# A change to a kernel

A Trainium2 kernel in Tile. Each change is traced through the code before it is run; then its result is given, and at the end why.

## The inputs

From the reference program:

~~~python
kernel_name = 'mk_recurrent_d1_jaxref_r8_1856e0'
~~~

The reference program's inputs, by name, type and shape:

~~~text
L0_attn_x: float32 [2, 1024, 512]
L0_attn_w_qkv: float32 [1536, 512]
L0_attn_b_qkv: float32 [1536]
L0_attn_w_out: float32 [512, 512]
L0_attn_b_out: float32 [512]
L0_ffn_w_gate: float32 [8, 170, 64]
L0_ffn_w_up: float32 [8, 170, 64]
L0_ffn_w_down: float32 [8, 64, 170]
~~~

## The kernel

This version passes the check below. Lines that stand in the diff are not repeated here, as marked.

~~~python
from contextlib import ExitStack
import numpy as np
import concourse.bass as bass
import concourse.tile as tile
from concourse import mybir
from concourse.masks import make_identity
from concourse._compat import with_exitstack
F32 = mybir.dt.float32
F32R = mybir.dt.float32r
BF16 = mybir.dt.bfloat16
AF = mybir.ActivationFunctionType
# ... lines 12 to 17 stand in the diff
H, HD = 32, 16
NG = H // 4
KD = D // P
C8, H8 = D // 8, 170
HID = 8 * H8
NM = (HID + P - 1) // P
# ... lines 24 to 29 stand in the diff
    for i in range(1, 8):
        s[0, i, i] = 1.0
        s[i, 0, i] = 1.0
        s[i, i, 0] = -1.0
    for a, b, c in _TRIPLES:
        for x, y, z in ((a, b, c), (b, c, a), (c, a, b)):
            s[x, y, z] = 1.0
            s[y, x, z] = -1.0
    terms = {}
    for (j, i, k), sign in s.items():
        assert (i, k) not in terms
        terms[i, k] = (j, sign)
    assert len(terms) == 64
    return terms
TERMS = octonion_terms()
@with_exitstack
def kernel_body(
    ctx: ExitStack,
    tc: tile.TileContext,
    x: bass.AP,
    wqk: bass.AP,
    wv: bass.AP,
    wo: bass.AP,
    bqk: bass.AP,
    bv: bass.AP,
    bo: bass.AP,
    wg: bass.AP,
    wu: bass.AP,
    wd: bass.AP,
    cmask: bass.AP,
    calibi: bass.AP,
    conehot: bass.AP,
    csel: bass.AP,
    out: bass.AP,
):
    nc = tc.nc
# ... lines 66 to 82 stand in the diff
            n = copies[0] % 4
            copies[0] += 1
            if n == 1:
                nc.scalar.mul(dst, src, sign)
            elif n == 3:
                nc.gpsimd.tensor_scalar_mul(dst, src, sign)
            else:
                nc.vector.tensor_scalar_mul(dst, src, sign)
        with tc.tile_pool(name="prep", bufs=2) as prep, tc.tile_pool(
            name="xin", bufs=6
        ) as xin, tc.tile_pool(name="nat", bufs=1) as natp, tc.tile_pool(
            name="ps_tr", bufs=3, space=PSUM
        ) as ps_tr, tc.tile_pool(name="ps_sum", bufs=2, space=PSUM) as ps_sum:
            def load_weight(src, name):
                w = prep.tile([P, HID], F32, tag="w", name=f"w_{name}", bufs=3)
                nc.scalar.dma_start(out=w[0:64, :], in_=src)
                nc.scalar.dma_start(out=w[64:128, :], in_=src)
                return w
            def ternary(w, name):
                part = prep.tile([64, 1], F32, tag="part", name=f"part_{name}")
                nc.vector.tensor_reduce(
                    part, w[0:64, :], AX.X, ALU.add, apply_absolute_value=True
                )
                tot = ps_sum.tile([P, 1], F32, tag="tot", name=f"tot_{name}")
                nc.tensor.matmul(tot, lhsT=ones, rhs=part, start=True, stop=True)
                sc = scale[name]
                n = 1.0 / (64 * HID)
                nc.vector.tensor_scalar_mul(sc[:, 0:1], tot, n)
                nc.vector.tensor_scalar_mul(sc[:, 1:2], sc[:, 0:1], 0.5)
                nc.vector.tensor_scalar_mul(sc[:, 2:3], sc[:, 0:1], -0.5)
                q = prep.tile([P, HID], F32, tag="q", name=f"q_{name}")
                nc.vector.tensor_scalar(q, w, sc[:, 2:3], None, ALU.is_lt)
                nc.vector.scalar_tensor_tensor(w, w, sc[:, 1:2], q, ALU.is_gt, ALU.subtract)
            def expand_in(w, m):
                for kt in range(KD):
                    for k in range(8):
                        for r in range(2):
                            j, sign = TERMS[2 * kt + r, k]
                            signed_copy(
                                m[r * 64 : (r + 1) * 64, kt, k * H8 : (k + 1) * H8],
                                w[r * 64 : (r + 1) * 64, j * H8 : (j + 1) * H8],
                                sign,
                            )
            def expand_down(w):
                nat = natp.tile([P, 4, HID], F32, name="nat")
                for kp in range(4):
                    for r in range(2):
                        for i in range(8):
                            j, sign = TERMS[i, 2 * kp + r]
                            signed_copy(
                                nat[r * 64 : (r + 1) * 64, kp, i * H8 : (i + 1) * H8],
                                w[r * 64 : (r + 1) * 64, j * H8 : (j + 1) * H8],
                                sign,
                            )
                for mt in range(NM):
                    fs = min(P, HID - mt * P)
                    pt = ps_tr.tile([P, 512], F32, tag="tr", name=f"ptd_{mt}")
                    for kp in range(4):
                        nc.tensor.transpose(
                            pt[:fs, kp * P : (kp + 1) * P],
                            nat[:, kp, mt * P : mt * P + fs],
                            ident,
                        )
                    nc.scalar.copy(md[:fs, mt, :], pt[:fs, :])
            def layer_norm(t):
                xt = xin.tile([P, D], F32, tag="xt", name=f"xt_{t}")
                nc.sync.dma_start(out=xt, in_=x[t * P : (t + 1) * P, :])
                st = prep.tile([P, 6], F32, tag="st", name=f"st_{t}")
                nc.vector.bn_stats(st, xt)
                mv = prep.tile([P, 2], F32, tag="mv", name=f"mv_{t}")
                nc.vector.bn_aggr(mv, st)
                sd = prep.tile([P, 1], F32, tag="sd", name=f"sd_{t}")
                nc.scalar.activation(sd, mv[:, 1:2], AF.Sqrt, bias=eps)
                rs = prep.tile([P, 1], F32, tag="rs", name=f"rs_{t}")
                nc.vector.reciprocal(rs, sd)
                xn = xin.tile([P, D], F32, tag="xn", name=f"xn_{t}", bufs=3)
                nc.vector.tensor_scalar(xn, xt, mv[:, 0:1], rs, ALU.subtract, ALU.mult)
                pt = ps_tr.tile([P, KD, P], F32, tag="tr", name=f"ptx_{t}")
# ... lines 161 to 166 stand in the diff
            for t in range(4):
                layer_norm(t)
            ternary(wgt, "g")
            ternary(wut, "u")
            expand_in(wgt, mg)
            expand_in(wut, mu)
            for t in range(4, NT // P):
                layer_norm(t)
            ternary(wdt, "d")
            expand_down(wdt)
        with tc.tile_pool(name="xs", bufs=2) as xs, tc.tile_pool(
            name="hid", bufs=3
        ) as hid, tc.tile_pool(name="ps_g", bufs=2, space=PSUM) as ps_g, tc.tile_pool(
            name="ps_u", bufs=2, space=PSUM
        ) as ps_u, tc.tile_pool(name="ps_d", bufs=1, space=PSUM) as ps_d:
            NB = NT // 512
            halves, downs = {}, {}
            def split(tb):
                src = xnT[:, :, tb * 512 : (tb + 1) * 512]
                xh = xs.tile([P, KD, 512], F32R, tag="xh", name=f"xh_{tb}")
                xl = xs.tile([P, KD, 512], F32R, tag="xl", name=f"xl_{tb}")
                nc.gpsimd.tensor_copy(xh, src)
                nc.vector.tensor_tensor(xl, src, xh, ALU.subtract)
                halves[tb] = (xh, xl)
            def gate_up(tb, mt):
                fs = min(P, HID - mt * P)
                rows = slice(mt * P, mt * P + fs)
                pg = ps_g.tile([P, 512], F32, tag="pg", name=f"pg_{tb}_{mt}")
                pu = ps_u.tile([P, 512], F32, tag="pu", name=f"pu_{tb}_{mt}")
                for ps, m in ((pg, mg), (pu, mu)):
                    for kt in range(KD):
                        for n, part in enumerate(halves[tb]):
                            nc.tensor.matmul(
                                ps[:fs, :],
                                lhsT=m[:, kt, rows],
                                rhs=part[:, kt, :],
                                start=(kt == 0 and n == 0),
                                stop=(kt == KD - 1 and n == 1),
                            )
                sg = hid.tile([P, 512], F32, tag="sg", name=f"sg_{tb}_{mt}")
                nc.scalar.activation(sg[:fs, :], pg[:fs, :], AF.Silu, scale=scale["g"][:fs, 0:1])
                h = hid.tile([P, 512], F32, tag="h", name=f"h_{tb}_{mt}")
                nc.vector.scalar_tensor_tensor(
                    h[:fs, :], pu[:fs, :], scale["u"][:fs, 0:1], sg[:fs, :], ALU.mult, ALU.mult
                )
                hh = hid.tile([P, 512], F32R, tag="hh", name=f"hh_{tb}_{mt}")
                hl = hid.tile([P, 512], F32R, tag="hl", name=f"hl_{tb}_{mt}")
                nc.scalar.copy(hh[:fs, :], h[:fs, :])
                nc.gpsimd.tensor_tensor(hl[:fs, :], h[:fs, :], hh[:fs, :], ALU.subtract)
                downs[tb, mt] = (hh, hl)
            def down(tb, mt):
                fs = min(P, HID - mt * P)
                if mt == 0:
                    downs[tb] = [
                        ps_d.tile([P, 512], F32, tag=f"pd{st}", name=f"pd_{tb}_{st}")
                        for st in range(4)
                    ]
                parts = downs.pop((tb, mt))
                for st, pd in enumerate(downs[tb]):
                    for n, part in enumerate(parts):
                        nc.tensor.matmul(
                            pd,
                            lhsT=part[:fs, st * P : (st + 1) * P],
                            rhs=md[:fs, mt, :],
                            start=(mt == 0 and n == 0),
                            stop=(mt == NM - 1 and n == 1),
# ... lines 233 to 241 stand in the diff
                if mt == 4 and tb + 1 < NB:
                    split(tb + 1)
                gate_up(tb, mt)
                if n:
# ... lines 246 to 280 stand in the diff
    nc.scalar.dma_start(out=wo_sb, in_=wo.rearrange("(k p) n -> p k n", p=P))
    ident16 = aw.tile([P, P], BF16, name="ident16")
    make_identity(nc, ident16)
    mask16 = aw.tile([P, P], BF16, name="mask16")
    nc.gpsimd.memset(mask16, 0.0)
    nc.gpsimd.affine_select(
        out=mask16,
        in_=mask16,
        pattern=[[1, P]],
        compare_op=ALU.is_ge,
        fill=-BIG,
# ... lines 292 to 310 stand in the diff
                    ps[:, 0:256],
                    lhsT=xnT[:, c, b * S + kt * P : b * S + (kt + 1) * P],
                    rhs=wv_sb[:, c, hh * 256 : (hh + 1) * 256],
                    start=(c == 0),
# ... lines 315 to 522 stand in the diff
    pos = np.arange(1 - S, 1, dtype=np.float32)
    alibi = np.float32(4.0) * (slopes[:, None] * pos[None, :])
    onehot = np.zeros((H, NG, P), np.float32)
    for h in range(H):
        onehot[h, h // 4, 32 * (h % 4) + ROW_A] = 1.0
    mask = np.where(
        np.arange(512)[None, :] - 384 > np.arange(P)[:, None], np.float32(-BIG), np.float32(0.0)
    ).astype(np.float32)
    sel = np.zeros((P, 2, 4, HD), np.float32)
    for i in range(4):
        sel[32 * i + HD, 0, i, :] = 1.0
        for d in range(HD):
            sel[32 * i + d, 1, i, d] = 1.0
    return {
        "cmask": mask,
        "calibi": alibi.astype(np.float32),
        "conehot": onehot.reshape(H, NG * P),
        "csel": sel.reshape(P, 128),
    }
def _layout(i):
    a = {k: np.asarray(v) for k, v in i.items()}
    w, bias = a["L0_attn_w_qkv"], a["L0_attn_b_qkv"]
    wqk = np.zeros((NG, P, KD, 2, 4, 32), w.dtype)
    wqk[..., :HD] = w[: 2 * D].reshape(2, NG, 4, HD, KD, P).transpose(1, 5, 4, 0, 2, 3)
    bqk = np.zeros((4, 32, 2, NG), bias.dtype)
    bqk[:, :HD] = bias[: 2 * D].reshape(2, NG, 4, HD).transpose(2, 3, 0, 1)
    bqk[:, ROW_A, 0, :] = 1.0
    bqk[:, ROW_M, 1, :] = -1.0
    return {
        "x": a["L0_attn_x"].reshape(NT, D),
        "wqk": wqk.reshape(NG, P, KD * 2 * P),
        "wv": w[2 * D :].T,
        "wo": a["L0_attn_w_out"].T,
        "bqk": bqk.reshape(P, 2 * NG),
        "bv": bias[2 * D :],
        "bo": a["L0_attn_b_out"],
        "wg": a["L0_ffn_w_gate"].transpose(2, 0, 1).reshape(C8, HID),
        "wu": a["L0_ffn_w_up"].transpose(2, 0, 1).reshape(C8, HID),
        "wd": a["L0_ffn_w_down"].transpose(1, 0, 2).reshape(C8, HID),
        **_constants(),
    }
def kernel(**inputs):
    import concourse.bacc as bacc
    from concourse.bass_utils import run_bass_kernel_spmd as run
    nc = bacc.Bacc("TRN2", target_bir_lowering=False, num_devices=1)
    arrays, args = {}, []
    for name, v in _layout(inputs).items():
        v = np.ascontiguousarray(v)
        arrays[f"in_{name}_dram"] = v
        args.append(
            nc.dram_tensor(
                f"in_{name}_dram", v.shape, mybir.dt.from_np(v.dtype), kind="ExternalInput"
            ).ap()
        )
    args.append(nc.dram_tensor("out_0_dram", (NT, D), F32, kind="ExternalOutput").ap())
    with tile.TileContext(nc) as tc:
        kernel_body(tc, *args)
    r = run(nc, [arrays], core_ids=[0])
    return r.results[0]["out_0_dram"].reshape(B, S, D)
~~~

## The check

Each version is built for the chip and then run in the instruction-level simulator with its race detector on. The run must end, and the outputs must be finite and agree with the reference within bounds. A version can fail by a data race, a semaphore race, a deadlock, NaN or inf, wrong values, a read of memory that it has not written, or a refusal by the build. The simulator fills memory that was never written with NaN and refuses most reads of bytes that still belong to an earlier tile. Tile gives a tile its slot at its first write; tiles of one tag take their slots in the order in which the code first writes them, while other ready work may be reordered; a deadlock over slots is found when the kernel is built.

## Change 1, to the kernel above

~~~diff
--- before.py
+++ after.py
@@ -12,6 +12,7 @@
 ALU = mybir.AluOpType
 AX = mybir.AxisListType
 PSUM = bass.MemoryType.PSUM
+DRAM = bass.MemoryType.DRAM
 P = 128
 B, S, D = 2, 1024, 512
 NT = B * S
@@ -24,6 +25,7 @@
 EPS = 1e-5
 BIG = 1e30
 ROW_M, ROW_A = 16, 17
+NR = 68
 _TRIPLES = [(1, 2, 3), (1, 4, 5), (1, 7, 6), (2, 4, 6), (2, 5, 7), (3, 4, 7), (3, 6, 5)]
 def octonion_terms():
     s = {(0, 0, 0): 1.0}
@@ -66,17 +68,18 @@
     const = ctx.enter_context(tc.tile_pool(name="const", bufs=1))
     ident = const.tile([P, P], F32, name="ident")
     make_identity(nc, ident)
-    ones = const.tile([64, P], F32, name="ones")
-    nc.gpsimd.memset(ones, 1.0)
     eps = const.tile([P, 1], F32, name="eps")
     nc.gpsimd.memset(eps, EPS)
     xnT = const.tile([P, KD, NT], F32, name="xnT")
-    gate = const.tile([P, NT // P, D], F32, name="gate")
+    dram = ctx.enter_context(tc.tile_pool(name="dram", bufs=1, space=DRAM))
+    gate = dram.tile([NT // P, P, D], F32, name="gate")
     with ExitStack() as ff:
         wpool = ff.enter_context(tc.tile_pool(name="ffw", bufs=1))
         mg = wpool.tile([P, KD, HID], F32R, name="mg")
         mu = wpool.tile([P, KD, HID], F32R, name="mu")
         md = wpool.tile([P, NM, D], F32R, name="md")
+        ones = wpool.tile([64, P], F32, name="ones")
+        nc.gpsimd.memset(ones, 1.0)
         scale = {n: wpool.tile([P, 3], F32, name=f"sc_{n}") for n in "gud"}
         copies = [0]
         def signed_copy(dst, src, sign):
@@ -161,6 +164,14 @@
                 for c in range(KD):
                     nc.tensor.transpose(pt[:, c, :], xn[:, c * P : (c + 1) * P], ident)
                 nc.scalar.copy(xnT[:, :, t * P : (t + 1) * P], pt)
+            al_dram = dram.tile([2, H, S], F32, name="al_dram")
+            al = natp.tile([H, S], F32, tag="al", name="al")
+            nc.scalar.dma_start(out=al, in_=calibi)
+            al2 = natp.tile([H, 2, S], F32R, tag="al2", name="al2")
+            nc.vector.tensor_copy(al2[:, 0, :], al)
+            nc.vector.tensor_tensor(al2[:, 1, :], al, al2[:, 0, :].bitcast(F32), ALU.subtract)
+            for n in range(2):
+                nc.sync.dma_start(out=al_dram[n], in_=al2[:, n, :].bitcast(F32))
             wgt = load_weight(wg, "g")
             wut = load_weight(wu, "u")
             wdt = load_weight(wd, "d")
@@ -233,9 +244,9 @@
                         )
                 if mt == NM - 1:
                     for st, pd in enumerate(downs[tb]):
-                        nc.scalar.activation(
-                            gate[:, tb * 4 + st, :], pd, AF.Silu, scale=scale["d"][:, 0:1]
-                        )
+                        ga = hid.tile([P, 512], F32, tag="ga", name=f"ga_{tb}_{st}", bufs=2)
+                        nc.scalar.activation(ga, pd, AF.Silu, scale=scale["d"][:, 0:1])
+                        nc.sync.dma_start(out=gate[tb * 4 + st], in_=ga)
             split(0)
             work = [(tb, mt) for tb in range(NB) for mt in range(NM)]
             for n, (tb, mt) in enumerate(work):
@@ -246,35 +257,53 @@
                     down(*work[n - 1])
             down(*work[-1])
     aw = ctx.enter_context(tc.tile_pool(name="aw", bufs=1))
-    wqp = ctx.enter_context(tc.tile_pool(name="wqp", bufs=2))
-    qkp = ctx.enter_context(tc.tile_pool(name="qkp", bufs=2))
+    wqp = ctx.enter_context(tc.tile_pool(name="wqp", bufs=1))
+    stg = ctx.enter_context(tc.tile_pool(name="stg", bufs=2))
     vp = ctx.enter_context(tc.tile_pool(name="vp", bufs=2))
-    pp = ctx.enter_context(tc.tile_pool(name="pp", bufs=7))
-    op = ctx.enter_context(tc.tile_pool(name="op", bufs=1))
+    pp = ctx.enter_context(tc.tile_pool(name="pp", bufs=2))
+    op = ctx.enter_context(tc.tile_pool(name="op", bufs=2))
     wk = ctx.enter_context(tc.tile_pool(name="wk", bufs=2))
-    ps_s = ctx.enter_context(tc.tile_pool(name="ps_s", bufs=4, space=PSUM))
-    ps_o = ctx.enter_context(tc.tile_pool(name="ps_o", bufs=2, space=PSUM))
+    spill = ctx.enter_context(tc.tile_pool(name="spill", bufs=2, space=DRAM))
+    ps_e = ctx.enter_context(tc.tile_pool(name="ps_e", bufs=3, space=PSUM))
+    ps_x = ctx.enter_context(tc.tile_pool(name="ps_x", bufs=2, space=PSUM))
+    ps_o = ctx.enter_context(tc.tile_pool(name="ps_o", bufs=1, space=PSUM))
     ps_m = ctx.enter_context(tc.tile_pool(name="ps_m", bufs=2, space=PSUM))
-    wq_tiles = {}
-    def load_wq(b, g):
-        t = wqp.tile([P, KD, 2 * P], F32, tag="wq", name=f"wq_{b}_{g}")
-        nc.sync.dma_start(out=t, in_=wqk[g].rearrange("p (k c) -> p k c", k=KD))
-        wq_tiles[b, g] = t
+    NP = NG // 2
+    VC = HD + 1
+    wq_raw, wq_tiles = {}, {}
+    def load_wq(gp):
+        t = wqp.tile([P, 2, KD, 2, 4, 32], F32, tag="wqr", name=f"wqr_{gp[0]}_{gp[1]}")
+        for n in range(2):
+            nc.sync.dma_start(
+                out=t[:, n].rearrange("p k w h e -> p (k w h e)"), in_=wqk[2 * gp[1] + n]
+            )
+        wq_raw[gp] = t
+    def compact_wq(gp):
+        t = wq_raw.pop(gp)
+        w = wqp.tile([P, KD, 2, P], F32, tag="wq", name=f"wq_{gp[0]}_{gp[1]}")
+        for n in range(2):
+            for k in range(KD):
+                nc.gpsimd.tensor_copy(
+                    w[:, k, :, n * 64 : (n + 1) * 64].rearrange("p w (h d) -> p w h d", d=HD),
+                    t[:, n, k, :, :, 0:HD],
+                )
+        wq_tiles[gp] = w
     wv_sb = aw.tile([P, KD, D], F32, name="wv_sb")
     nc.scalar.dma_start(out=wv_sb, in_=wv.rearrange("(k p) n -> p k n", p=P))
-    bqk_sb = aw.tile([P, 2 * NG], F32, name="bqk_sb")
-    nc.sync.dma_start(out=bqk_sb, in_=bqk)
+    load_wq((0, 0))
+    bqk_sb = aw.tile([P, 2, NP], F32, name="bqk_sb")
+    for n in range(2):
+        for i in range(4):
+            nc.scalar.dma_start(
+                out=bqk_sb[n * 64 + i * HD : n * 64 + (i + 1) * HD, :, :],
+                in_=bqk[i * 32 : i * 32 + HD, :].rearrange(
+                    "d (w g n) -> d w g n", w=2, n=2
+                )[:, :, :, n],
+            )
     bv_sb = aw.tile([P, D], F32, name="bv_sb")
     nc.sync.dma_start(out=bv_sb, in_=bv.partition_broadcast(P))
-    load_wq(0, 0)
-    alibi = aw.tile([H, S], F32, name="alibi")
-    nc.scalar.dma_start(out=alibi, in_=calibi)
-    onehot = aw.tile([H, NG * P], F32, name="onehot")
-    nc.scalar.dma_start(out=onehot, in_=conehot)
     mask = aw.tile([P, 512], F32, name="mask")
     nc.scalar.dma_start(out=mask, in_=cmask)
-    sel = aw.tile([P, 128], F32, name="sel")
-    nc.scalar.dma_start(out=sel, in_=csel)
     bo_sb = aw.tile([P, D], F32, name="bo_sb")
     nc.sync.dma_start(out=bo_sb, in_=bo.partition_broadcast(P))
     wo_sb = aw.tile([P, KD, D], F32, name="wo_sb")
@@ -292,19 +321,22 @@
         base=0,
         channel_multiplier=-1,
     )
-    rowmax = []
+    q_stack, k_stack = [], []
     for n in range(2):
-        t = aw.tile([P, 4, P], F32, name=f"rowmax{n}")
-        nc.gpsimd.memset(t, 0.0)
-        rowmax.append(t)
-    v_tiles, qk_tiles, o_tiles = {}, {}, {}
+        q = aw.tile([P, 4, S], F32R, name=f"q_stack{n}")
+        nc.gpsimd.memset(q[64:66].bitcast(F32), 1.0)
+        q_stack.append(q)
+        k = aw.tile([P, 4, S], F32R, name=f"k_stack{n}")
+        nc.gpsimd.memset(k[64:68].bitcast(F32), -1.0)
+        k_stack.append(k)
+    v_tiles, o_tiles, parts = {}, {}, {}
     def v_steps(b, hh):
-        v = vp.tile([P, 8, 16, 32], F32, tag="v", name=f"v_{b}_{hh}")
-        v_tiles[b, hh] = v
         def clear():
-            nc.gpsimd.memset(v, 0.0)
-            nc.gpsimd.memset(v[:, :, :, HD : HD + 1], 1.0)
+            v = vp.tile([P, 8, 16 * VC + 16], F32, tag="v", name=f"v_{b}_{hh}")
+            v_tiles[b, hh] = v
+            nc.gpsimd.memset(v, 1.0)
         def project(kt):
+            v = v_tiles[b, hh]
             ps = ps_m.tile([P, 512], F32, tag="m", name=f"pv_{b}_{hh}_{kt}")
             for c in range(KD):
                 nc.tensor.matmul(
@@ -315,208 +347,294 @@
                     stop=(c == KD - 1),
                 )
             nc.vector.tensor_tensor(
-                v[:, kt, :, 0:HD],
+                v[:, kt, 0 : 16 * VC].rearrange("p (h e) -> p h e", e=VC)[:, :, 0:HD],
                 ps[:, 0:256].rearrange("p (h d) -> p h d", d=HD),
                 bv_sb[:, hh * 256 : (hh + 1) * 256].rearrange("p (h d) -> p h d", d=HD),
                 ALU.add,
             )
         return [clear] + [lambda kt=kt: project(kt) for kt in range(8)]
-    def qk_steps(b, g):
-        wq = wq_tiles.pop((b, g))
-        qT = qkp.tile([P, S], F32, tag="qT", name=f"qT_{b}_{g}")
-        kT = qkp.tile([P, S], F32, tag="kT", name=f"kT_{b}_{g}")
-        qk_tiles[b, g] = (qT, kT)
-        def project(c, which, dst):
-            ps = ps_m.tile([P, 512], F32, tag="m", name=f"pqk_{b}_{g}_{which}_{c}")
+    def qk_steps(b, gp):
+        def project(which, c):
+            if which == 0 and c == 0:
+                compact_wq((b, gp))
+                parts[b, gp] = [
+                    spill.tile([2, P, S], F32, tag=f"sp{w}", name=f"sp_{b}_{gp}_{w}")
+                    for w in range(2)
+                ]
+                n = b * NP + gp + 1
+                if n < B * NP:
+                    load_wq((n // NP, n % NP))
+            w = wq_tiles[b, gp]
+            ps = ps_m.tile([P, 512], F32, tag="m", name=f"pqk_{b}_{gp}_{which}_{c}")
             for kt in range(KD):
                 nc.tensor.matmul(
                     ps,
-                    lhsT=wq[:, kt, which * P : (which + 1) * P],
+                    lhsT=w[:, kt, which, :],
                     rhs=xnT[:, kt, b * S + c * 512 : b * S + (c + 1) * 512],
                     start=(kt == 0),
-                    stop=(which == 0 and kt == KD - 1),
-                )
-            if which == 1:
-                nc.tensor.matmul(
-                    ps,
-                    lhsT=onehot[:, g * P : (g + 1) * P],
-                    rhs=alibi[:, c * 512 : (c + 1) * 512],
-                    start=False,
-                    stop=True,
-                )
-            col = which * NG + g
-            nc.scalar.activation(
-                dst[:, c * 512 : (c + 1) * 512],
-                ps,
-                AF.Identity,
-                bias=bqk_sb[:, col : col + 1],
-            )
-        return [
-            lambda c=c, w=w, d=d: project(c, w, d)
-            for c in range(2)
-            for w, d in ((1, kT), (0, qT))
-        ]
-    def max_steps(b, g, qc, par):
-        qT, kT = qk_tiles[b, g]
-        mx = rowmax[par]
-        part = wk.tile([P, 16], F32, tag="part", name=f"mp_{b}_{g}_{qc}")
-        def step(tl, c):
+                    stop=(kt == KD - 1),
+                )
+            bias = bqk_sb[:, which, gp : gp + 1]
+            st = stg.tile([P, 2, 512], F32R, tag="st", name=f"st_{b}_{gp}_{which}_{c}")
+            nc.scalar.activation(st[:, 0, :], ps, AF.Identity, bias=bias)
+            nc.vector.scalar_tensor_tensor(
+                st[:, 1, :], ps, bias, st[:, 0, :].bitcast(F32), ALU.add, ALU.subtract
+            )
+            nc.sync.dma_start(
+                out=parts[b, gp][which][:, :, c * 512 : (c + 1) * 512].rearrange(
+                    "l p n -> p l n"
+                ),
+                in_=st.bitcast(F32),
+            )
+        return [lambda w=w, c=c: project(w, c) for w in range(2) for c in range(2)]
+    def fill_steps(b, g):
+        n = (b * NG + g) % 2
+        def step():
+            q, k = parts[b, g // 2]
+            lo = (g % 2) * 64
+            def heads(t, l):
+                return t[l, lo : lo + 64, :].rearrange("(h d) n -> d h n", d=HD)
+            for r in range(4):
+                rows = slice(r * HD, (r + 1) * HD)
+                nc.sync.dma_start(out=q_stack[n][rows].bitcast(F32), in_=heads(q, r // 2))
+                nc.sync.dma_start(out=k_stack[n][rows].bitcast(F32), in_=heads(k, r % 2))
+            nc.sync.dma_start(
+                out=k_stack[n][64:66].bitcast(F32), in_=al_dram[:, 4 * g : 4 * g + 4, :]
+            )
+        return [step]
+    def max_steps(b, g, qc):
+        q, k = q_stack[(b * NG + g) % 2], k_stack[(b * NG + g) % 2]
+        tiles = {}
+        def begin():
+            tiles["mx"] = wk.tile([P, 4, 4], F32, tag="mx", name=f"mx_{b}_{g}_{qc}")
+            tiles["part"] = wk.tile([P, 16], F32, tag="part", name=f"mp_{b}_{g}_{qc}")
+        def step(tl, i, c):
+            if (tl, i, c) == (0, 0, 0):
+                begin()
             t = 4 * qc + tl
             n = 512 if c < qc else (tl + 1) * P
-            pss = []
-            for i in range(4):
-                r = slice(32 * i, 32 * i + 32)
-                ps = ps_s.tile([P, 512], F32, tag="s", name=f"s1_{b}_{g}_{t}_{c}_{i}")
-                nc.tensor.matmul(
-                    ps[:, :n],
-                    lhsT=qT[r, t * P : (t + 1) * P],
-                    rhs=kT[r, c * 512 : c * 512 + n],
-                    start=True,
-                    stop=True,
-                )
-                pss.append(ps)
-            for i, ps in enumerate(pss):
-                pm = part[:, tl * 4 + i : tl * 4 + i + 1]
-                if c < qc:
-                    nc.vector.tensor_reduce(pm, ps, AX.X, ALU.max)
-                    continue
-                scr = wk.tile([P, 512], F32, tag="scr", name=f"scr_{b}_{g}_{t}_{i}")
-                nc.vector.tensor_tensor_reduce(
-                    out=scr[:, :n],
-                    in0=ps[:, :n],
-                    in1=mask[:, 512 - n : 512],
-                    scale=1.0,
-                    scalar=pm if qc else -3.0e38,
-                    op0=ALU.add,
-                    op1=ALU.max,
-                    accum_out=mx[:, tl, 32 * i + ROW_M : 32 * i + ROW_M + 1],
-                )
-        def place():
+            ps = ps_x.tile([P, 512], F32, tag="x", name=f"s1_{b}_{g}_{t}_{c}_{i}")
+            nc.tensor.matmul(
+                ps[:, :n],
+                lhsT=q[0:66, i, t * P : (t + 1) * P],
+                rhs=k[0:66, i, c * 512 : c * 512 + n],
+                start=True,
+                stop=True,
+            )
+            pm = tiles["part"][:, tl * 4 + i : tl * 4 + i + 1]
+            if c < qc:
+                nc.vector.tensor_reduce(pm, ps, AX.X, ALU.max)
+                return
+            scr = wk.tile([P, 512], F32, tag="scr", name=f"scr_{b}_{g}_{t}_{i}", bufs=1)
+            nc.vector.tensor_tensor_reduce(
+                out=scr[:, :n],
+                in0=ps[:, :n],
+                in1=mask[:, 512 - n : 512],
+                scale=1.0,
+                scalar=pm if qc else -3.0e38,
+                op0=ALU.add,
+                op1=ALU.max,
+                accum_out=tiles["mx"][:, tl, i : i + 1],
+            )
+        return [
+            lambda tl=tl, i=i, c=c: step(tl, i, c)
+            for tl in range(4)
+            for c in range(qc + 1)
+            for i in range(4)
+        ], tiles
+    def place_steps(b, g, qc, tiles):
+        q = q_stack[(b * NG + g) % 2]
+        def split():
+            mx = tiles["mx"]
+            rm = wk.tile([P, 4, 4, 2], F32, tag="rm", name=f"rm_{b}_{g}_{qc}")
+            tiles["rm"] = rm
+            nc.vector.tensor_copy(rm[:, :, :, 0].bitcast(F32R), mx)
+            nc.vector.tensor_tensor(rm[:, :, :, 1], mx, rm[:, :, :, 0], ALU.subtract)
+        def turn():
             ps = ps_m.tile([P, 512], F32, tag="m", name=f"pm_{b}_{g}_{qc}")
             for tl in range(4):
-                nc.tensor.transpose(ps[:, tl * P : (tl + 1) * P], mx[:, tl, :], ident)
-            cols = slice(qc * 512, (qc + 1) * 512)
-            nc.vector.tensor_tensor(qT[:, cols], ps, qT[:, cols], ALU.add)
-        return [
-            lambda tl=tl, c=c: step(tl, c) for tl in range(4) for c in range(qc + 1)
-        ] + [place]
-    def attend_steps(b, g, qc):
-        qT, kT = qk_tiles[b, g]
-        v = v_tiles[b, g // 4]
-        if (g, qc) == (0, 0):
-            o_tiles[b] = op.tile([P, KD, S], F32, tag="oT", name=f"oT_{b}")
-        oT = o_tiles[b]
-        po = ps_o.tile([P, 512], F32, tag="po", name=f"po_{b}_{g}_{qc}")
+                nc.tensor.transpose(
+                    ps[0:8, tl * P : (tl + 1) * P],
+                    tiles["rm"][:, tl].rearrange("p h l -> p (h l)"),
+                    ident,
+                )
+            mr = wk.tile([8, 512], F32R, tag="mr", name=f"mr_{b}_{g}_{qc}")
+            nc.scalar.copy(mr, ps[0:8, :])
+            for i in range(4):
+                nc.sync.dma_start(
+                    out=q[66:68, i, qc * 512 : (qc + 1) * 512].bitcast(F32),
+                    in_=mr[2 * i : 2 * i + 2, :].bitcast(F32),
+                )
+        return split, turn
+    def attend_steps(b, g, qc, late):
+        n = (b * NG + g) % 2
+        q, k = q_stack[n], k_stack[n]
         last = 4 * qc + 3
-        probs = {}
-        def scores(kt):
+        tiles = {}
+        def scores(kt, i):
+            if i == 0:
+                tiles[kt] = pp.tile([P, 4, 512], F32, tag="p", name=f"p_{b}_{g}_{qc}_{kt}")
             n0 = max(0, kt * P - qc * 512)
-            n = 512 - n0
-            pss = []
+            w = 512 - n0
+            ps = ps_e.tile([P, 512], F32, tag="e", name=f"s2_{b}_{g}_{qc}_{kt}_{i}")
+            nc.tensor.matmul(
+                ps[:, :w],
+                lhsT=k[0:NR, i, kt * P : (kt + 1) * P],
+                rhs=q[0:NR, i, qc * 512 + n0 : (qc + 1) * 512],
+                start=True,
+                stop=(kt < 4 * qc),
+            )
+            if kt >= 4 * qc:
+                nc.tensor.matmul(ps[:, 0:P], lhsT=ident16, rhs=mask16, start=False, stop=True)
+            nc.scalar.activation(tiles[kt][:, i, :w], ps[:, :w], AF.Exp, scale=0.25)
+        def values(kt):
+            if kt == 0:
+                tiles["po"] = ps_o.tile([P, 512], F32, tag="po", name=f"po_{b}_{g}_{qc}")
+            n0 = max(0, kt * P - qc * 512)
+            v = v_tiles[b, g // 4]
+            pr = tiles.pop(kt)
             for i in range(4):
-                r = slice(32 * i, 32 * i + 32)
-                ps = ps_s.tile([P, 512], F32, tag="s", name=f"s2_{b}_{g}_{qc}_{kt}_{i}")
+                h = (g % 4) * 4 + i
                 nc.tensor.matmul(
-                    ps[:, :n],
-                    lhsT=kT[r, kt * P : (kt + 1) * P],
-                    rhs=qT[r, qc * 512 + n0 : (qc + 1) * 512],
-                    start=True,
-                    stop=(kt < 4 * qc),
-                )
-                pss.append(ps)
-            if kt >= 4 * qc:
-                for ps in pss:
-                    nc.tensor.matmul(
-                        ps[:, 0:P], lhsT=ident16, rhs=mask16, start=False, stop=True
-                    )
-            probs[kt] = (n0, [])
-            for i, ps in enumerate(pss):
-                pr = pp.tile([P, 512], F32, tag="p", name=f"p_{b}_{g}_{qc}_{kt}_{i}")
-                nc.scalar.activation(pr[:, :n], ps[:, :n], AF.Exp, scale=0.25)
-                probs[kt][1].append(pr)
-        def values(kt):
-            n0, prs = probs.pop(kt)
-            for i, pr in enumerate(prs):
-                nc.tensor.matmul(
-                    po[32 * i : 32 * i + 32, n0:512],
-                    lhsT=v[:, kt, (g % 4) * 4 + i, :],
-                    rhs=pr[:, : 512 - n0],
+                    tiles["po"][32 * i : 32 * i + 32, n0:512],
+                    lhsT=v[:, kt, h * VC : h * VC + 32],
+                    rhs=pr[:, i, : 512 - n0],
                     start=(kt == 0),
                     stop=(kt == last),
                 )
-        def step(kt):
-            if kt <= last:
-                scores(kt)
-            if kt > 0:
-                values(kt - 1)
-        def finish():
-            rows = slice((g % 2) * 64, (g % 2) * 64 + 64)
-            posb = wk.tile([P, 512], F32, tag="posb", name=f"posb_{b}_{g}_{qc}")
-            nc.scalar.copy(posb, po)
-            pl = ps_m.tile([P, 512], F32, tag="m", name=f"pl_{b}_{g}_{qc}")
-            pc = ps_m.tile([P, 512], F32, tag="m", name=f"pc_{b}_{g}_{qc}")
-            nc.tensor.matmul(pl[rows, :], lhsT=sel[:, 0:64], rhs=posb, start=True, stop=True)
-            nc.tensor.matmul(pc[rows, :], lhsT=sel[:, 64:128], rhs=posb, start=True, stop=True)
-            rl = wk.tile([P, 512], F32, tag="rl", name=f"rl_{b}_{g}_{qc}")
-            nc.vector.reciprocal(rl[rows, :], pl[rows, :])
+        def copy_out():
+            posb = wk.tile([P, 512], F32, tag="posb", name=f"posb_{b}_{g}_{qc}", bufs=1)
+            nc.scalar.copy(posb, tiles["po"])
+            tiles["posb"] = posb
+        def normalise():
+            if g == 0:
+                o_tiles[b, qc] = op.tile([P, 4, D], F32, tag="o", name=f"o_{b}_{qc}")
+            pt = ps_m.tile([P, 4, 4, 32], F32, tag="m", name=f"pt_{b}_{g}_{qc}")
+            for tl in range(4):
+                nc.tensor.transpose(
+                    pt[:, tl, :, :].rearrange("p h e -> p (h e)"),
+                    tiles["posb"][:, tl * P : (tl + 1) * P],
+                    ident,
+                )
+            rl = wk.tile([P, 4, 4, 1], F32, tag="rl", name=f"rl_{b}_{g}_{qc}")
+            nc.vector.reciprocal(rl, pt[:, :, :, HD : HD + 1])
             nc.vector.tensor_tensor(
-                oT[rows, g // 2, qc * 512 : (qc + 1) * 512],
-                pc[rows, :],
-                rl[rows, :],
+                o_tiles[b, qc][:, :, g * 64 : (g + 1) * 64].rearrange(
+                    "p t (h d) -> p t h d", d=HD
+                ),
+                pt[:, :, :, 0:HD],
+                rl.to_broadcast([P, 4, 4, HD]),
                 ALU.mult,
             )
-        return [lambda kt=kt: step(kt) for kt in range(last + 2)] + [finish]
+        def drain():
+            steps, late[:] = list(late), []
+            for s in steps:
+                s()
+        steps = []
+        for kt in range(last + 1):
+            for i in range(4):
+                steps.append(lambda kt=kt, i=i: scores(kt, i))
+            if kt == 0:
+                steps.append(drain)
+            else:
+                steps.append(lambda kt=kt: values(kt - 1))
+        def leave():
+            late.append(lambda: values(last))
+            late.append(copy_out)
+            late.append(normalise)
+        return steps + [leave]
     def out_steps(b):
-        oT = o_tiles[b]
+        turned = {}
+        def turn(t):
+            pt = ps_m.tile([P, 512], F32, tag="m", name=f"pot_{b}_{t}")
+            for c in range(KD):
+                nc.tensor.transpose(
+                    pt[:, c * P : (c + 1) * P],
+                    o_tiles[b, t // 4][:, t % 4, c * P : (c + 1) * P],
+                    ident,
+                )
+            oT = wk.tile([P, KD, P], F32, tag="oT", name=f"oT_{b}_{t}")
+            nc.scalar.copy(oT.rearrange("p c q -> p (c q)"), pt)
+            turned[t] = oT
         def step(t):
+            if t == 0:
+                turn(0)
+            if t + 1 < S // P:
+                turn(t + 1)
+            oT = turned.pop(t)
             n = b * (S // P) + t
-            xt = wk.tile([P, D], F32, tag="xr", name=f"xr_{n}")
+            xt = wk.tile([P, D], F32, tag="xr", name=f"xr_{n}", bufs=1)
             nc.sync.dma_start(out=xt, in_=x[n * P : (n + 1) * P, :])
+            ga = wk.tile([P, D], F32, tag="ga", name=f"gi_{n}", bufs=1)
+            nc.sync.dma_start(out=ga, in_=gate[n])
             ps = ps_m.tile([P, 512], F32, tag="m", name=f"pout_{n}")
             for c in range(KD):
                 nc.tensor.matmul(
                     ps,
-                    lhsT=oT[:, c, t * P : (t + 1) * P],
+                    lhsT=oT[:, c, :],
                     rhs=wo_sb[:, c, :],
                     start=(c == 0),
                     stop=(c == KD - 1),
                 )
-            y = wk.tile([P, D], F32, tag="y", name=f"y_{n}")
+            y = wk.tile([P, D], F32, tag="y", name=f"y_{n}", bufs=1)
             nc.vector.tensor_tensor(y, ps, bo_sb, ALU.add)
-            nc.gpsimd.tensor_tensor(y, y, gate[:, n, :], ALU.mult)
+            nc.gpsimd.tensor_tensor(y, y, ga, ALU.mult)
             nc.gpsimd.tensor_tensor(y, y, xt, ALU.add)
             nc.sync.dma_start(out=out[n * P : (n + 1) * P, :], in_=y)
         return [lambda t=t: step(t) for t in range(S // P)]
-    def interleave(a, b):
-        na, nb = len(a), len(b)
-        ia = ib = 0
-        while ia < na or ib < nb:
-            if ib >= nb or (ia < na and ia * nb <= ib * na):
-                a[ia]()
-                ia += 1
-            else:
-                b[ib]()
-                ib += 1
-    units = [(b, g) for b in range(B) for g in range(NG)]
-    pending = []
-    par = 0
-    for u, (b, g) in enumerate(units):
-        for qc in range(2):
-            ahead = []
-            if qc == 0:
-                if g % 4 == 0:
-                    ahead += v_steps(b, g // 4)
-                ahead += qk_steps(b, g)
-            elif u + 1 < len(units):
-                ahead.append(lambda n=units[u + 1]: load_wq(*n))
-            ahead += max_steps(b, g, qc, par)
-            par ^= 1
-            interleave(ahead, pending)
-            pending = attend_steps(b, g, qc)
-            if (g, qc) == (NG - 1, 1):
-                pending += out_steps(b)
-    for step in pending:
-        step()
+    def merge(*lists):
+        keyed = []
+        for n, (steps, end) in enumerate(lists):
+            for k, s in enumerate(steps):
+                keyed.append(((k + 0.5) / len(steps) * end, n, k, s))
+        for _, _, _, s in sorted(keyed, key=lambda e: e[:3]):
+            s()
+    units = [(b, g, qc) for b in range(B) for g in range(NG) for qc in range(2)]
+    NU = len(units)
+    fillers = {u: [] for u in range(-1, NU)}
+    def spread(steps, first, last):
+        first, last = max(first, -1), max(last, -1)
+        for k, s in enumerate(steps):
+            fillers[first + k * (last - first + 1) // len(steps)].append(s)
+    for b in range(B):
+        for hh in range(2):
+            u = b * 2 * NG + hh * NG
+            spread(v_steps(b, hh), u - 8, u - 1)
+        for gp in range(NP):
+            u = b * 2 * NG + 4 * gp
+            spread(qk_steps(b, gp), u - 6, u - 3)
+        for g in range(NG):
+            u = 2 * (b * NG + g)
+            spread(fill_steps(b, g), u - 2, u - 2)
+    tail = []
+    for b in range(B):
+        u = (b + 1) * 2 * NG
+        for k, s in enumerate(out_steps(b)):
+            at = u - 1 + (k + 1) // 3
+            (fillers[at] if at < NU else tail).append(s)
+    for s in fillers[-1]:
+        s()
+    late = []
+    m, tiles = max_steps(*units[0])
+    for s in m:
+        s()
+    for s in place_steps(*units[0], tiles):
+        s()
+    for u in range(NU):
+        m, place = [], ()
+        if u + 1 < NU:
+            m, tiles = max_steps(*units[u + 1])
+            split, turn = place_steps(*units[u + 1], tiles)
+            place = (split, lambda: None, lambda: None, turn)
+        merge(
+            (attend_steps(*units[u], late), 1.0),
+            (m + list(place), 0.8),
+            (fillers[u], 1.0),
+        )
+    for s in late:
+        s()
+    for s in tail:
+        s()
 def _constants():
     m = np.arange(1, H + 1, dtype=np.float32) * np.float32(8 / H)
     slopes = (np.float32(1.0) / np.power(np.float32(2.0), m)).astype(np.float32)
~~~

### Trace

1. The hunks in order.
 - The constants add `DRAM` and `NR = 68`.
 - `ones` moves to `ffw`, and `gate` becomes a DRAM tile [16,128,512].
 - The prep block adds `al`, `al2` (natp) and `al_dram`.
 - `down` now stages through `ga` and stores to `gate`.
 - The attention pools change: PSUM tags e×3, x×2, po×1, m×2. `wqr`/`wq` get one buffer, `stg` two, and the DRAM spill tags `sp0`/`sp1` two each.
 - `bqk_sb` is repacked. `q_stack`/`k_stack` (F32R, [P,4,S], two each) replace `rowmax`.
 - `v` is packed at stride 17. The qk, fill, max, place, attend and out steps are rewritten.
 - The driver becomes `merge`, `spread`, `fillers` and `late`.

2. Does the attention phase fit? Bytes per partition, with small tiles rounded to 32:
 - const is 512+32+32768 = 33312.
 - aw is 8192+32+2048·3+8192+512+65536 = 88608.
 - wqp is 8192+4096 = 12288, and stg is 8192.
 - vp is 2·8·288·4 = 18432, pp is 16384, op is 16384.
 - wk is mx 128, part 128, scr 2048, rm 256, mr 4096, posb 2048, rl 128, oT 4096, xr+ga+y 6144, which makes 19072.
 - The sum is 212672, against about 212,800. It fits with about 150 to spare; the 512 bytes of `ones` left in const would have broken it. The Trainium skill's SBUF page gives about 208 KiB usable, so the margin is thin. The version before sums to 211168.

3. Do prep and PSUM fit? Prep is about 33 K const, 67 K ffw, 27 K prep, 18 K xin and 34 K nat/al/al2, near 180 K. PSUM in attention is 3+2+1+2 = 8 banks, exactly the total.

4. Weights. `t[:, n, k, :, :, 0:HD]` puts head h, dim d of group 2gp+n at column n·64+16h+d. The bias DMA places source row 32i+d, column w·8+2g+n, at partition n·64+16i+d. The two match. `wqr` is reloaded only after `compact_wq` has read it, and Tile tracks that release. The bias source has a non-contiguous last dim, which lowers to a descriptor per element: slow, but legal.

5. Stack contents. q rows 16r..16r+15 take half r//2 and k rows take half r%2, so r=0..3 gives all four hi/lo products. Rows 64:66 are q = 1 and k = alibi hi/lo. Rows 66:68 are q = max hi/lo and k = -1. Does pass one read rows 66:68 of q before they are written? It uses `q[0:66...]`, so no. `scores` uses 0:68 after `turn` has filled its 512 columns. The memsets start at partition 64; the other partial-partition writes are DMAs.

6. Are the F32R bytes legitimate? `st`, `al2` and `mr` are written by ScalarE or VectorE as F32R. The DMAs bitcast both sides to F32, so there is no cast on an HWDGE queue. Constants 1 and -1 are exact. Whether a builder check dislikes an F32-typed producer for an F32R operand is not shown.

7. `fill_steps` shapes: the `"(h d) n -> d h n"` source is [16,4,1024] and the target rows are [16,4,1024]; alibi is [2,4,1024] on both sides. For group g it runs in filler 2g-2 and overwrites the stack of g-2, whose last scores are in unit 2g-3. Max for unit 2g runs in unit 2g-1, after it. Group 0 fills in filler -1, after all four gp 0 projections.

8. Spill tiles: gp starts at u-6, and its readers are at u-2 and u. gp+2 starts at u+2. gp 1 has k·3//4 = 0,0,1,2, giving fillers -1,-1,0,1; its first reader is in filler 2.

9. Values: the highest head slice is 15·17 = 255 to 287, inside 288. Columns past the 17th are other heads' finite numbers or the 1.0 pad, and output rows 17..31 are ignored. Column 16 stays 1.0 from `memset(v, 1.0)`. Each head writes its own quadrant, `start` at kt=0 covers all 512 columns, and later kt narrow to n0.

10. p slots: scores(kt+1) precede values(kt), two live; unit u's kt=0 tile coexists with the previous unit's last, which `drain` consumes before kt=1. po with one buffer: values(0) comes after `drain` has issued `copy_out`. No cycle.

11. Is an o tile read before its last group is written? Group 7, qc 0 is normalised in unit 15's drain, key 4.5/41 = 0.11. Filler 15 holds project7, a qk step, out0 and out1, so out0 sits at 2.5/4 = 0.63. turn(4) needs unit 15's result, drained in unit 16 at 4.5/21 = 0.214. out3 is sixth of seven there, 5.5/7 = 0.79. At b=1, out0 is at 0.25 against 0.11 in unit 31, and turn(4) runs in `tail` after `late`.

12. o slot reuse: o(1,0) is first written in unit 17 and turn(0..3) are out by unit 16. o(1,1) is first written in unit 18 and turn(7) is in unit 17.

13. v slot reuse: v(1,0) clears in filler 8 at 2.5/4 = 0.63, after the drain at 0.214. v(1,1) clears in filler 16 at 0.5/7 = 0.07, before the drain that issues values(7) of unit 15, which reads v(0,1) in that slot. Is this a deadlock? The values matmul needs p and v(0,1), both written, and the po tile, already held. None depends on the memset. project(0) can hold one m slot while its add waits, and values needs no m slot. Independent work may pass the waiting memset, and the release follows the late reader.

14. Max placement: `rm` hi/lo transposes to rows 2h+l, and `mr[2i:2i+2]` lands on q[66:68, i], both [2,512]. `merge` scales this to 0.8 of the unit before. The q columns written are the next unit's, not those being read.

15. Normalise: `rl` [P,4,4,1] broadcast to [P,4,4,16] with one PSUM input is legal. Out: oT has two slots with turn(t+1) before pout(t), and turn(t+2) comes after. DRAM `gate` is a tile, so its loads wait for the stores.

16. Weighing: no certain fault appears. The riskiest access is the v(1,1) clear against unit 15's late read, closed by `late.append(lambda: values(last))` needing nothing behind the clear. The remaining doubts are the thin margin and unseen builder checks on F32R. The forecast is a pass.

Verdict before the run: it passes the check (chance of passing: 77 in 100).

### Result

The version passed the check. It also gave the right result on a Trainium2 chip.

## Why change 1 passed

A near version deadlocked:

~~~text
DeadlockException: Deadlock detected!
Tile o_1_6738 (needed by I-6746, InstTensorTensor from kernel.py::516) is waiting for a slot of tag 'o' of pool 'op' (bufs=1); all of that tag's slots are held by o_0_2829.
Tile wq_1_3_8239 (needed by I-8240, InstTensorCopy from kernel.py::286) is waiting for a slot of tag 'wq' of pool 'wqp' (bufs=1); all of that tag's slots are held by wq_1_2_7228.
Tile pot_0_4_7107 (needed by I-7108, InstMatmult from kernel.py::548) is waiting for a slot of tag 'm' of pool 'ps_m' (bufs=2); all of that tag's slots are held by pt_1_0_0_6739, pt_1_0_1_7082.
[cut]
~~~

From that version to this one (the hunks that bear on the fault; 5 others are left out):

~~~diff
--- before.py
+++ after.py
@@ -262,5 +262,5 @@
     vp = ctx.enter_context(tc.tile_pool(name="vp", bufs=2))
     pp = ctx.enter_context(tc.tile_pool(name="pp", bufs=2))
-    op = ctx.enter_context(tc.tile_pool(name="op", bufs=1))
+    op = ctx.enter_context(tc.tile_pool(name="op", bufs=2))
     wk = ctx.enter_context(tc.tile_pool(name="wk", bufs=2))
     spill = ctx.enter_context(tc.tile_pool(name="spill", bufs=2, space=DRAM))
@@ -503,6 +508,6 @@
             tiles["posb"] = posb
         def normalise():
-            if (g, qc) == (0, 0):
-                o_tiles[b] = op.tile([P, S // P, D], F32, tag="o", name=f"o_{b}")
+            if g == 0:
+                o_tiles[b, qc] = op.tile([P, 4, D], F32, tag="o", name=f"o_{b}_{qc}")
             pt = ps_m.tile([P, 4, 4, 32], F32, tag="m", name=f"pt_{b}_{g}_{qc}")
             for tl in range(4):
@@ -515,5 +520,5 @@
             nc.vector.reciprocal(rl, pt[:, :, :, HD : HD + 1])
             nc.vector.tensor_tensor(
-                o_tiles[b][:, 4 * qc : 4 * qc + 4, g * 64 : (g + 1) * 64].rearrange(
+                o_tiles[b, qc][:, :, g * 64 : (g + 1) * 64].rearrange(
                     "p t (h d) -> p t h d", d=HD
                 ),
@@ -547,5 +550,7 @@
             for c in range(KD):
                 nc.tensor.transpose(
-                    pt[:, c * P : (c + 1) * P], o_tiles[b][:, t, c * P : (c + 1) * P], ident
+                    pt[:, c * P : (c + 1) * P],
+                    o_tiles[b, t // 4][:, t % 4, c * P : (c + 1) * P],
+                    ident,
                 )
             oT = wk.tile([P, KD, P], F32, tag="oT", name=f"oT_{b}_{t}")
@@ -602,7 +607,10 @@
             u = 2 * (b * NG + g)
             spread(fill_steps(b, g), u - 2, u - 2)
-        if b + 1 < B:
-            u = (b + 1) * 2 * NG
-            spread(out_steps(b), u + 1, u + 4)
+    tail = []
+    for b in range(B):
+        u = (b + 1) * 2 * NG
+        for k, s in enumerate(out_steps(b)):
+            at = u - 1 + (k + 1) // 3
+            (fillers[at] if at < NU else tail).append(s)
     for s in fillers[-1]:
         s()
@@ -626,5 +634,5 @@
     for s in late:
         s()
-    for s in out_steps(B - 1):
+    for s in tail:
         s()
 def _constants():
~~~

The easiest place to break was the reuse of the `o` slots across the batch boundary. Tiles of one tag take slots in code order, so a new tile's first write must not come ahead of reads of the tile it replaces when those reads need something that the write's chain holds.

The near version kept one `o` tile per batch with `bufs=1`. `normalise` for (1,0,0), drained in unit 17, first writes `o_1`. `spread(out_steps(b), u + 1, u + 4)` put the batch-0 output steps in fillers 17 to 20, so reads of `o_0` remained. The message closes the cycle: `o_1_6738` waits for `o_0_2829`; `pot_0_4_7107`, which reads `o_0`, waits for tag `m`; both `m` slots are held by `pt_1_0_0_6739` and `pt_1_0_1_7082`. The first of these is read by the multiply waiting for `o_1`.

Here `o_tiles[b, qc]` is one tile per half with `bufs=2`, and `at = u - 1 + (k + 1) // 3` starts output in filler 15. turn(3), the last read of o(0,0), is issued in filler 16, before o(1,0) is written in unit 17. turn(7), the last read of o(0,1), is in filler 17, before o(1,1) in unit 18. The slot rule comes from the stated checker rules and the message; the order comes from the code.

The trace in hindsight. The forecast was right. Steps 11 and 12 decided it: results are normalised before they are turned, and both old `o` tiles are fully read before their slots are wanted. The positions recount: 0.11 against 0.63, 0.214 against 0.79, and turn(7) in unit 17 against a first write in unit 18.

Step 6 is false in "The DMAs bitcast both sides to F32": the spill and `al_dram` stores bitcast only the F32R source, as their DRAM tiles are already F32. Its conclusion of no cast stands.

The space sum of 212672 is right, and the build accepted it with about 150 bytes to spare. The result also settles the F32R doubt in step 6 and the reordering past the waiting v(1,1) memset assumed in step 13.

To carry over. When output work of one batch is overlapped with the next, list for each slot the last read of the old tile and the first write of the new one in issue order, and check that no read left behind needs a PSUM slot held by work waiting for that write.
